# A change to a kernel

A Trainium2 kernel in raw Bass. Each change is traced through the code before it is run; then its result is given, and at the end why.

## The inputs

From the reference program:

~~~python
kernel_name = 'mk_gnn_resnorm_d4_gnn_r8_f93c7e'
~~~

The reference program's inputs, by name, type and shape:

~~~text
x: float32 [6250, 128]
src: int32 [106250]
dst: int32 [106250]
edge_type_40: int32 [106250]
L0_gnn_rFeatures: float32 [40, 128]
L0_gnn_relation_weights: float32 [40, 128, 128]
L0_gnn_loop_weight: float32 [128, 128]
L1_gnn_W: float32 [128, 256]
L1_gnn_att_src: float32 [4, 64]
L1_gnn_att_dst: float32 [4, 64]
L1_gnn_bias: float32 [256]
L1_gnn_fc_w: float32 [256, 128]
L1_gnn_fc_b: float32 [128]
L2_gnn_W_proj: float32 [128, 128]
L2_gnn_score_src: float32 [1, 4, 32]
L2_gnn_score_tgt: float32 [1, 4, 32]
L2_gnn_W_skip: float32 [128, 128]
L2_gnn_bias: float32 [128]
~~~

## The kernel

This version passes the check below. Parts that the changes do not touch are left out, as marked.

~~~python
import concourse.bass as bass
from concourse import mybir
from contextlib import ExitStack
fp32 = mybir.dt.float32
bf16 = mybir.dt.bfloat16
i32 = mybir.dt.int32
u8 = mybir.dt.uint8
ALU = mybir.AluOpType
ACT = mybir.ActivationFunctionType
AX = mybir.AxisListType
DVE_ENGINE = [mybir.EngineType.DVE]
PE_ENGINE = [mybir.EngineType.PE]
P = 128
D = 128
N = 6250
E = 106250
R = 40
HEADS = 4
F1 = 64
F2 = 32
CAPS, CD = 8, 16
ROUTINGS = 6
NT = -(-N // P)
NTP = NT + 1
NP = NTP * P
LAST = N - (NT - 1) * P
EJ = -(-E // P)
ELAST = E - (P - 1) * EJ
SU = 16
EJP = -(-EJ // SU) * SU
NCH = -(-(EJ + NT) // 16) * 16
CQ = 4
NQ = NCH // CQ
RING = 4
SLOTS = P * NCH
NPAIR = -(-((EJ + NT - 1 + NT) // 2) // 16) * 16
# ... lines 37 to 42 stand in the diff
            tiles.load(k + tiles.offset, 1)
        for off, fn in stages:
            if 0 <= k + off < count:
                fn(k + off, (k + off) % RING)
    first, last = 2, (count - 4) // RING
    for k in range(-4, first * RING):
        peeled(k)
    def turn(i):
        if tiles is not None:
            tiles.load(i * RING + tiles.offset, RING)
        for s in range(RING):
            for off, fn in stages:
                fn(i * RING + (s + off), (s + off) % RING)
    if straight:
        for i in range(first, last):
            turn(i)
    else:
        with eng.Fori(first, last) as i:
            turn(i)
    for k in range(last * RING, count + 4):
        peeled(k)
def gnn_resnorm_kernel(nc, x_in, src_in, dst_in, type_in, rfeat, relw, loopw,
                       w1, att_s, att_d, bias1, fcw, fcb,
                       wproj, sc_s, sc_t, wskip, bias2, out):
    ctx = ExitStack()
    with ctx:
        def sb(name, shape, dt, where=ctx):
            return where.enter_context(nc.sbuf_tensor(name, shape, dt))
        def sem(name, where=None):
            if where is None:
                return ctx.enter_context(nc.semaphore(name))
            where.sems.append(nc.alloc_semaphore(name))
            return where.sems[-1]
        class Phase(ExitStack):
            def __init__(self):
                super().__init__()
                self.sems = []
            def __exit__(self, *exc):
                if self.sems and exc[0] is None:
                    nc.clear_and_free_semaphores(self.sems)
                    nc.all_engine_barrier()
                return super().__exit__(*exc)
        s_tick = sem("waits_taken")
        ps = ctx.enter_context(nc.psum_tensor("ps", [P, 8, 512], fp32))
# ... lines 87 to 102 left out
        pair_tile = sb("pair_tile", [1, NPAIR], i32)
        pair_at = sb("pair_at", [1, NPAIR], i32)
        pair_ok = sb("pair_ok", [P, NPAIR, 2], fp32)
# ... lines 106 to 108 left out
        with Phase() as ph:
# ... lines 110 to 113 left out
            GRP = R * D // 512
            WRAP = 2
            UN = 4
# ... lines 117 to 152 left out
            pair_past = sb("pair_past", [NT, NPAIR + 1], fp32, ph)
            odd_past = sb("odd_past", [P, NPAIR + 1], fp32, ph)
            pair_tmp = sb("pair_tmp", [1, NPAIR], fp32, ph)
# ... lines 156 to 199 left out
            with nc.Block() as block:
                @block.sync
                def _(sp):
# ... lines 203 to 223 left out
                    flat = rfeat.rearrange("r d -> (r d)").unsqueeze(0)
                    sp.dma_start(rf_b[:, 0:R * D], flat.broadcast_to([P, R * D])).then_inc(s_w, 16)
                    sp.dma_start(rf_b[:, R * D:], flat[:, 0:WRAP * 512].broadcast_to([P, WRAP * 512])).then_inc(s_w, 16)
                    sp.wait_ge(s_w, 48)
                    for m in range(GROUPS):
                        sp.wait_ge(s_yc, m + 1)
                        for t, col, at, width in pieces(m):
                            sp.dma_start(y_view[t:t + 1, :, col:col + width].rearrange("t p w -> (t p) w"),
                                         y_out[:, m % YS, at:at + width]).then_inc(s_yo[m % YS], 16)
# ... lines 233 to 255 left out
                def _(dve):
                    v = nc.vector
                    n = [0]
                    def link(ins):
                        n[0] += 1
                        ins.then_inc(s_v, 1)
                        dve.wait_ge(s_v, n[0])
# ... lines 263 to 288 left out
                    link(v.scalar_tensor_tensor(out=tmp_f[:], in0=rank[:], scalar=float(R),
                                                in1=tmp_f[:], op0=ALU.mult, op1=ALU.add))
# ... lines 291 to 301 left out
                    link(v.tensor_tensor_scan(ends[:], onesf[:, 0:NT], nch_f[:], 0.0, ALU.mult, ALU.add))
                    link(v.tensor_tensor(run[:], ends[:], nch_f[:], ALU.subtract))
                    link(v.tensor_scalar(run[:], run[:], float(P), -1.0, ALU.mult, ALU.add))
                    link(v.tensor_tensor(base[:], ps[:, 6, 64:64 + NT], run[:], ALU.add))
                    v.nop().then_inc(s_base, 1)
                    def scan(t, a, b, out):
                        v.tensor_tensor_scan(out, one.broadcast_to([P, b - a]), eq[:, t, a:b], base[:, t:t + 1],
                                             ALU.mult, ALU.add).then_inc(s_scan, 1)
# ... lines 310 to 314 left out
                    def rows(a, b):
# ... lines 316 to 321 left out
                        link(v.scalar_tensor_tensor(out=rank[:, w], in0=tmp_f[:, w], scalar=float(NCH),
                                                    in1=rank[:, w], op0=ALU.mult, op1=ALU.add))
                        link(v.tensor_scalar(tmp_f[:, w], tile_b[:, w], float(NT), None, ALU.is_ge))
                        link(v.scalar_tensor_tensor(out=tmp_f[:, w], in0=own_row[:, w], scalar=float(SLOTS),
                                                    in1=tmp_f[:, w], op0=ALU.add, op1=ALU.mult))
# ... lines 327 to 371 left out
                    link(v.scalar_tensor_tensor(out=odd[:], in0=npr_f[:], scalar=2.0, in1=nch_f[:],
                                                op0=ALU.mult, op1=ALU.subtract))
                    v.tensor_tensor_scan(pair_ends[:], onesf[:, 0:NT], npr_f[:], 0.0, ALU.mult, ALU.add)\
# ... lines 375 to 378 left out
                    v.tensor_scalar(pair_past[:], chunk_no[:, 0:NPAIR + 1], pair_col[:, 0:1], None, ALU.is_ge)\
                     .then_inc(s_pp, 1)
                    dve.wait_ge(s_pt, 1)
                    link(v.tensor_copy(pair_tile[:], ps[0:1, 7, 0:NPAIR]))
                    link(v.tensor_copy(odd_past[:], ps[:, 0, 0:NPAIR + 1]))
                    v.nop().then_inc(s_free, 1)
                    link(v.scalar_tensor_tensor(out=pair_tmp[:], in0=chunk_no[0:1, 0:NPAIR], scalar=2.0,
                                                in1=odd_past[0:1, 0:NPAIR], op0=ALU.mult, op1=ALU.subtract))
                    link(v.tensor_scalar(pair_at[:], pair_tmp[:], float(NCH - 2), None, ALU.min))
                    link(v.memset(pair_ok[:], 1.0))
                    link(v.scalar_tensor_tensor(out=pair_ok[:, :, 1], in0=odd_past[:, 0:NPAIR], scalar=1.0,
                                                in1=odd_past[:, 1:NPAIR + 1], op0=ALU.add, op1=ALU.subtract))
                    dve.wait_ge(s_w, 48)
                    for m in range(GROUPS):
# ... lines 393 to 395 left out
                        at = UN * m % GRP * 512
                        v.tensor_tensor(y_out[:, m % YS, :],
                                        ps[:, m % 2 * UN:m % 2 * UN + UN, :].rearrange("p a w -> p (a w)"),
                                        rf_b[:, at:at + UN * 512], ALU.add).then_inc(s_yc, 1)
                @block.scalar
                def _(act):
                    for t in range(NA):
# ... lines 403 to 405 left out
                        nc.scalar.activation(junk[:], eq[:, t, :], ACT.Copy, accum_out=cnt[:, t:t + 1])\
                          .then_inc(s_cnt_a, 1)
                    for m in range(XG):
                        a, b = 4 * m, min(4 * m + 4, NTP)
                        act.wait_ge(s_xtp, m + 1)
                        nc.scalar.activation(x_t[:, a * P:b * P], ps[:, 6 + m % 2, 0:(b - a) * P], ACT.Copy)\
                          .then_inc(s_xt, 1)
                @block.tensor
                def _(pe):
# ... lines 415 to 444 left out
                    nc.tensor.matmul(ps[0:1, 7, 0:NPAIR], onesf[0:NT, 0:1], pair_past[:, 0:NPAIR],
                                     start=True, stop=True)
                    nc.tensor.matmul(ps[:, 0, 0:NPAIR + 1], odd_rows[:], pair_past[:], start=True, stop=True)\
# ... lines 448 to 513 left out
        class Tiles:
# ... lines 515 to 522 left out
            def __getitem__(self, at):
                s, c = at
                return self.regs[((s - self.offset) % RING) * CQ + c] if self.quads > 1 else self.regs[c]
        class TilesAhead:
# ... lines 527 to 537 left out
            def __getitem__(self, at):
                q, c = at
# ... lines 540 to 549 left out
        def normalizer(name, ph):
# ... lines 551 to 558 left out
            def dve_part(dve, link):
                v = nc.vector
                link(v.tensor_reduce(mean[:], x_sb[:], AX.X, ALU.add))
                link(v.tensor_scalar(mean[:], mean[:], 1.0 / D, None, ALU.mult))
# ... lines 563 to 566 left out
                v.tensor_scalar(var[:], var[:], 1.0 / D, 1e-5, ALU.mult, ALU.add).then_inc(s_var, 1)
                dve.wait_ge(s_std, 1)
                link(v.reciprocal(std[:], std[:]))
                link(v.tensor_tensor(x_sb[:], x_sb[:], std[:].unsqueeze(2).broadcast_to([P, NTP, D]), ALU.mult))
# ... lines 571 to 578 left out
            def link(ins):
                count[0] += 1
                ins.then_inc(s, 1)
                dve.wait_ge(s, base + count[0])
# ... lines 583 to 676 left out
        def dense_layer(name, ph, first, k, f, fc_in, fc_b, h_b, w_in, s_in, d_in, skip_in, skip_b,
# ... lines 678 to 730 left out
            with nc.Block() as block:
# ... lines 732 to 757 left out
                def _(dve):
                    v = nc.vector
                    link = linker(dve, s_l)
                    if first:
# ... lines 762 to 765 left out
                        link(v.reciprocal(den[:], den[:]))
                    else:
                        link(v.reciprocal(den[:], acc[:, :, k * D:k * D + HEADS]))
                    for a, b in PIECES:
                        if first:
                            v.tensor_tensor(feats[:, a:b, :], acc[:, a:b, 0:D],
                                            den[:, a:b, :].broadcast_to([P, b - a, D]), ALU.mult).then_inc(s_h, 1)
                        else:
                            v.tensor_tensor(feats[:, a:b, :].rearrange("p t (h f) -> p t h f", h=HEADS),
                                            acc[:, a:b, 0:k * D].rearrange("p t (h f) -> p t h f", h=HEADS),
                                            den[:, a:b, :].unsqueeze(3).broadcast_to([P, b - a, HEADS, k * D // HEADS]),
                                            ALU.mult).then_inc(s_h, 1)
# ... lines 778 to 781 left out
                    link(v.tensor_tensor(attw[:], att[:], wts[:, 0:hf].unsqueeze(1).broadcast_to([P, 2, hf]), ALU.mult))
# ... lines 783 to 793 left out
                    def centre(p):
# ... lines 795 to 797 left out
                        link(v.tensor_scalar(mean[:, a:b], mean[:, a:b], 1.0 / D, None, ALU.mult))
# ... lines 799 to 801 left out
                    def variance(p):
# ... lines 803 to 805 left out
                        v.tensor_scalar(var[:, a:b], var[:, a:b], 1.0 / D, 1e-5, ALU.mult, ALU.add).then_inc(s_var, 1)
                    def scale(p):
                        a, b = PIECES[p]
                        dve.wait_ge(s_std, p + 1)
                        link(v.reciprocal(std[:, a:b], std[:, a:b]))
                        dve.wait_ge(s_cen, p + 1)
                        v.tensor_tensor(x_sb[:, a:b, :], x_sb[:, a:b, :],
                                        std[:, a:b].unsqueeze(2).broadcast_to([P, b - a, D]), ALU.mult)\
# ... lines 814 to 864 left out
                def _(act):
                    def turned(g):
# ... lines 867 to 870 left out
                        for n in range(k):
                            out_ap = st_a[:, g % 2, n, 0:(b - a) * P]
                            in_ap = ps[:, turn_a[g % 2 * k + n], 0:(b - a) * P]
                            if first:
                                nc.scalar.activation(out_ap, in_ap, ACT.Copy).then_inc(s_sa, 1)
# ... lines 876 to 885 left out
                    def x_turned(g):
# ... lines 887 to 890 left out
                        nc.scalar.activation(st_b[:, g % 2, 0:(b - a) * P], ps[:, turn_b[g % 2], 0:(b - a) * P], ACT.Copy)\
# ... lines 892 to 970 left out
        def source_maximum(name, f, t_tab, keep_tab, most):
# ... lines 972 to 974 left out
            with Phase() as ph:
# ... lines 976 to 999 left out
                with nc.Block() as block:
# ... lines 1001 to 1026 left out
                    def _(dve):
# ... lines 1028 to 1039 left out
                        v.tensor_scalar(far[:], ident[:].unsqueeze(1).broadcast_to([P, HEADS, P]), -BIG, None,
                                        ALU.mult).then_inc(s_ini, 1)
# ... lines 1042 to 1064 left out
                    def _(act):
                        def pack(q, s):
# ... lines 1067 to 1069 left out
                            nc.scalar.activation(parts[:, s, :].rearrange("p (c w) -> p c w", w=HP),
                                                 ring[:, s].bitcast(bf16)[:, :, 2 * W:2 * RW], ACT.Copy)\
                              .then_inc(s_pack, 1)
                        def line(q, s):
# ... lines 1074 to 1076 left out
                            nc.scalar.activation(lines[:, s, :], turned(s), ACT.Copy).then_inc(s_line, 1)
# ... lines 1078 to 1101 left out
        def target_rows(name, ph, a_src, a_dst, most, exp_n, own):
# ... lines 1103 to 1107 left out
            with nc.Block() as block:
                @block.vector
                def _(dve):
# ... lines 1111 to 1115 left out
                    link(v.scalar_tensor_tensor(out=own[:], in0=own[:], scalar=0.2, in1=own[:],
                                                op0=ALU.mult, op1=ALU.max))
                    link(v.tensor_tensor(most[:], most[:], a_dst[:], ALU.add))
                    m = both[:, :, HEADS:2 * HEADS]
                    link(v.scalar_tensor_tensor(out=m, in0=most[:], scalar=0.2, in1=most[:],
                                                op0=ALU.mult, op1=ALU.max))
# ... lines 1122 to 1124 left out
                def _(act):
                    act.wait_ge(s_m, 1)
                    nc.scalar.activation(own[:], own[:], ACT.Exp).then_inc(s_g, 1)
        def attend_pairs(name, f, t_tab, keep_tab, exp_n, own):
# ... lines 1129 to 1132 left out
            NO = NPAIR // OP
            OC = 2 * OP
            ZR, HR, WR, MS = 4, 8, 2, 3
            HB_AHEAD = 2
            with Phase() as ph:
# ... lines 1138 to 1143 left out
                most_ok = sb(f"caps_{name}", [P, 2 * NPAIR], fp32, ph)
# ... lines 1145 to 1152 left out
                s_e = sem(f"exponentials_{name}", ph)
# ... lines 1154 to 1164 left out
                def hot_bytes(g, at):
                    return hb[:, g % HR].rearrange("p a c w -> p (a c) w")[:, :, at:at + P]
# ... lines 1167 to 1170 left out
                def score_of(g):
                    at = OC * 2 * HEADS
                    return ps[:, 6 + g % 2, at:at + OC * HEADS].rearrange("p (c h) -> p c h", h=HEADS)
                with nc.Block() as block:
# ... lines 1175 to 1202 left out
                    def _(pool):
                        for g in range(NO):
                            pool.wait_ge(s_e, g + 1)
                            if g >= MS:
                                pool.wait_ge(s_sum, (g - MS + 1) * OP)
                            nc.gpsimd.tensor_tensor(
                                msg[:, g % MS, :, 0:hf].rearrange("p c (h f) -> p c h f", f=f),
                                rows_of(g)[:, :, 0:hf].rearrange("p c (h f) -> p c h f", f=f),
                                msg[:, g % MS, :, hf:W].unsqueeze(3).broadcast_to([P, OC, HEADS, f]), ALU.mult)\
                              .then_inc(s_msg, 1)
                    @block.vector
                    def _(dve):
                        v = nc.vector
                        v.tensor_scalar(most_ok[:], pair_ok[:].rearrange("p a c -> p (a c)"), -1.0, BIG,
                                        ALU.add, ALU.mult).then_inc(s_ini, 1)
                        dve.wait_ge(s_ini, 1)
                        def sent(g):
                            dve.wait_ge(s_exp, g + 1)
                            if g >= 2:
                                dve.wait_ge(s_e, g - 1)
# ... lines 1223 to 1230 left out
                        def score_low(g):
                            dve.wait_ge(s_s, 6 * g + 2)
                            v.tensor_scalar(low[:, g % 2], score_of(g), 0.2, None, ALU.mult).then_inc(s_s, 1)
# ... lines 1234 to 1244 left out
                        def begin():
                            dve.wait_ge(s_own, 16)
                            a = acc[:, :, 0:hf].rearrange("p t (h f) -> p t h f", f=f)
                            v.tensor_tensor(a, a, own[:].unsqueeze(3).broadcast_to([P, NTP, HEADS, f]), ALU.mult)\
# ... lines 1249 to 1283 left out
                        dve.wait_ge(s_acc, NPAIR)
                    @block.scalar
                    def _(act):
                        def widen(g):
# ... lines 1288 to 1290 left out
                            nc.scalar.activation(wide[:, g % WR], hot_bytes(g, 0), ACT.Copy).then_inc(s_wide, 1)
                        def exponential(g):
# ... lines 1293 to 1295 left out
                            nc.scalar.activation(msg[:, g % MS, :, hf:W], score_of(g), ACT.Exp).then_inc(s_e, 1)
                        def hot(g):
                            if g >= WR:
                                act.wait_ge(s_sum, (g - 1) * OP)
                            nc.scalar.activation(hots[:, g % WR], hot_bytes(g, P), ACT.Copy).then_inc(s_hot, 1)
# ... lines 1301 to 1338 left out
        def attend_batches(name, f, t_tab, a_dst, last_neg, top_neg):
# ... lines 1340 to 1342 left out
            BC = 16
            NB = NCH // BC
            ZR, HR, WR, NR = 3, 3, 2, 4
            GROUPS = ((0, 3), (3, 6), (6, 9), (9, 12), (12, 14), (14, 16))
            NG = len(GROUPS)
            with Phase() as ph:
# ... lines 1349 to 1377 left out
                s_e = sem(f"exponentials_{name}", ph)
# ... lines 1379 to 1382 left out
                def sums(c):
                    bank, at = (c // 3, c % 3) if c < 12 else (4 + (c - 12) // 2, c % 2)
                    return ps[:, bank, at * W:(at + 1) * W]
# ... lines 1386 to 1397 left out
                with nc.Block() as block:
# ... lines 1399 to 1416 left out
                    def _(dve):
# ... lines 1418 to 1426 left out
                        def scores(b):
# ... lines 1428 to 1435 left out
                            if b >= WR:
                                dve.wait_ge(s_e, b - WR + 1)
                            v.tensor_scalar(low[:, b % WR], sent, 0.2, None, ALU.mult).then_inc(s_sc, 1)
# ... lines 1439 to 1450 left out
                        def messages(b):
                            dve.wait_ge(s_f, b + 1)
                            for c0 in range(0, BC, BC // 2):
                                c = slice(c0, c0 + BC // 2)
                                v.tensor_tensor(
# ... lines 1456 to 1458 left out
                                    .broadcast_to([P, BC // 2, HEADS, f]), ALU.mult)\
                                 .then_inc(s_m, 1)
                        tiles = TilesAhead(DVE_ENGINE)
                        def add(b, n):
                            dve.wait_ge(s_sum, NG * b + n + 1)
                            s = b % NR
                            for c in range(*GROUPS[n]):
                                at = b * BC + c
                                tile = tiles[at // CQ, at % CQ]
                                a = acc[:, bass.ds(tile, 1), 0:W].rearrange("p t w -> p (t w)")
                                if at:
                                    dve.wait_ge(s_acc, at)
                                if c == 0:
                                    v.scalar_tensor_tensor(out=a, in0=a, scalar=fade[:, s:s + 1], in1=sums(c),
                                                           op0=ALU.mult, op1=ALU.add).then_inc(s_acc, 1)
                                else:
                                    v.tensor_tensor(a, sums(c), a, ALU.add).then_inc(s_acc, 1)
                                if at:
                                    dve.wait_ge(s_last, at)
# ... lines 1478 to 1494 left out
                        at = (NB - 1) % NR
                        v.tensor_copy(top_neg[:], neg[:, at:at + 1]).then_inc(s_l, 1)
                    @block.scalar
                    def _(act):
                        def widen(b):
# ... lines 1500 to 1502 left out
                            nc.scalar.activation(wide[:, b % WR], hb[:, b % HR, :, 0:P], ACT.Copy).then_inc(s_wide, 1)
                        def shift(b):
                            s, before = b % NR, (b - 1) % NR
                            act.wait_ge(s_bc, b + 1)
                            nc.scalar.activation(neg[:, s:s + 1], spread(b), ACT.Copy, scale=-1.0).then_inc(s_neg, 1)
                            act.wait_ge(s_neg, b + 1)
                            nc.scalar.activation(fade[:, s:s + 1], neg[:, before:before + 1], ACT.Exp,
# ... lines 1510 to 1512 left out
                            nc.scalar.activation(factors(b).rearrange("p (c h) -> p c h", h=HEADS), low[:, b % WR], ACT.Exp,
                                                 bias=neg[:, s:s + 1]).then_inc(s_f, 1)
                            nc.scalar.activation(msg[:, b % WR, :, hf:W], low[:, b % WR], ACT.Exp,
                                                 bias=neg[:, s:s + 1]).then_inc(s_e, 1)
                        def hot(b):
                            if b >= WR:
                                act.wait_ge(s_sum, NG * (b - WR + 1))
                            nc.scalar.activation(hots[:, b % WR], hb[:, b % HR, :, P:2 * P], ACT.Copy).then_inc(s_hot, 1)
# ... lines 1521 to 1528 left out
                    def _(pe):
                        tiles = TilesAhead(PE_ENGINE)
                        pe.wait_ge(s_ini, 1)
                        def expand(b):
# ... lines 1533 to 1536 left out
                            for c in range(BC):
                                at = b * BC + c
                                last = nc.tensor.matmul(
                                    expanded(b)[:, c * HW:(c + 1) * HW], wide[:, b % WR, c, :],
                                    exp_n[:, bass.ds(tiles[at // CQ, at % CQ], 1), :, :].rearrange("p t k w -> p (t k w)"),
# ... lines 1542 to 1550 left out
                        def totals(b):
                            pe.wait_ge(s_hot, b + 1)
                            for n, (c0, c1) in enumerate(GROUPS):
                                if c0 == 0:
                                    pe.wait_ge(s_e, b + 1)
# ... lines 1556 to 1598 left out
        with Phase() as l2:
# ... lines 1600 to 1607 left out
            with Phase() as ph:
# ... lines 1609 to 1614 left out
                with nc.Block() as block:
                    @block.vector
                    def _(dve):
# ... lines 1618 to 1621 left out
                        link(v.tensor_tensor(den[:], acc[:, :, D:D + HEADS], rf, ALU.mult))
                        link(v.tensor_scalar(den[:], den[:], 1e-16, None, ALU.add))
                        link(v.reciprocal(den[:], den[:]))
                        link(v.tensor_tensor(den[:], den[:], rf, ALU.mult))
                        a = acc[:, :, 0:D]
                        link(v.tensor_tensor(a.rearrange("p t (h f) -> p t h f", f=F2),
                                             a.rearrange("p t (h f) -> p t h f", f=F2),
                                             den[:].unsqueeze(3).broadcast_to([P, NTP, HEADS, F2]), ALU.mult))
# ... lines 1630 to 1637 left out
                    def _(act):
                        nc.scalar.activation(last_neg[:], last_neg[:], ACT.Exp, bias=top_neg[:, 0:1], scale=-1.0)\
                          .then_inc(s_rf, 1)
                        act.wait_ge(s_low, 1)
                        nc.scalar.activation(low[:], low[:], ACT.Exp).then_inc(s_ex, 1)
# ... lines 1643 to 1645 left out
        with Phase() as l3:
# ... lines 1647 to 1650 left out
            nrm = sb("nrm", [P, NTP * CAPS], fp32, l3)
            def capsule_norm(dve, link, src, dst, s_from, s_to, base):
# ... lines 1653 to 1658 left out
                link(v.reciprocal(nrm[:], nrm[:]))
                link(v.tensor_tensor(dst[:].rearrange("p t (k c) -> p (t k) c", c=CD),
                                     src[:].rearrange("p t (k c) -> p (t k) c", c=CD),
                                     nrm[:].unsqueeze(2).broadcast_to([P, NTP * CAPS, CD]), ALU.mult))
# ... lines 1663 to 1685 left out
            def first_round(name):
                OC = 8
                NO = NCH // OC
                ZR, WR = 5, 2
                with Phase() as ph:
# ... lines 1691 to 1695 left out
                    prod = sb(f"prod_{name}", [P, OC * CAPS, CD], fp32, ph)
                    dot = sb(f"dot_{name}", [P, 2, OC * CAPS], fp32, ph)
                    ex = sb(f"ex_{name}", [P, 2, OC * CAPS], fp32, ph)
                    share = sb(f"share_{name}", [P, 2, OC * CAPS], fp32, ph)
                    tot = sb(f"tot_{name}", [P, 2, OC], fp32, ph)
# ... lines 1701 to 1708 left out
                    s_dot = sem(f"dots_{name}", ph)
                    s_e = sem(f"exponentials_{name}", ph)
                    s_p = sem(f"inverses_{name}", ph)
# ... lines 1712 to 1723 left out
                    with nc.Block() as block:
# ... lines 1725 to 1754 left out
                        def _(dve):
                            v = nc.vector
                            tiles = TilesAhead(DVE_ENGINE)
                            def product(g):
                                dve.wait_ge(s_z[g % ZR], rows_gathered(g))
                                dve.wait_ge(s_exp, g + 1)
                                if g >= 1:
                                    dve.wait_ge(s_dot, g)
                                up = ps[:, 2 * (g % 2):2 * (g % 2) + 2, :].rearrange("p b (c d) -> p (b c) d", d=D)
                                v.tensor_tensor(prod[:].rearrange("p (c k) d -> p c (k d)", k=CAPS), up, z[:, g % ZR],
                                                ALU.mult).then_inc(s_prod, 1)
                            def reduce(g):
                                dve.wait_ge(s_prod, g + 1)
                                if g >= 2:
                                    dve.wait_ge(s_e, g - 1)
                                v.tensor_reduce(dot[:, g % 2, :], prod[:], AX.X, ALU.add).then_inc(s_dot, 1)
                            def total_share(g):
                                dve.wait_ge(s_e, g + 1)
                                v.tensor_reduce(tot[:, g % 2, :], ex[:, g % 2, :].rearrange("p (c k) -> p c k", k=CAPS),
                                                AX.X, ALU.add).then_inc(s_p, 1)
                            def share_inverse(g):
                                dve.wait_ge(s_p, 2 * g + 1)
                                v.reciprocal(tot[:, g % 2, :], tot[:, g % 2, :]).then_inc(s_p, 1)
                            def shares(g):
                                dve.wait_ge(s_p, 2 * g + 2)
                                if g >= 2:
                                    dve.wait_ge(s_msg, g - 1)
                                v.tensor_tensor(share[:, g % 2, :].rearrange("p (c k) -> p c k", k=CAPS),
                                                ex[:, g % 2, :].rearrange("p (c k) -> p c k", k=CAPS),
                                                tot[:, g % 2, :].unsqueeze(2).broadcast_to([P, OC, CAPS]), ALU.mult)\
                                 .then_inc(s_share, 1)
                            def message(g):
# ... lines 1787 to 1789 left out
                                v.tensor_tensor(
                                    msg[:, g % WR].rearrange("p c (k d) -> p c k d", d=CD),
                                    z[:, g % ZR].rearrange("p c (k d) -> p c k d", d=CD),
                                    share[:, g % 2, :].rearrange("p (c k) -> p c k", k=CAPS).unsqueeze(3)
                                    .broadcast_to([P, OC, CAPS, CD]), ALU.mult).then_inc(s_msg, 1)
                            def add(g, c):
                                if c == 0:
                                    dve.wait_ge(s_sum, g + 1)
                                at = g * OC + c
                                if at:
                                    dve.wait_ge(s_acc, at)
                                t = u_sum[:, bass.ds(tiles[at // CQ, at % CQ], 1), :].rearrange("p t w -> p (t w)")
# ... lines 1802 to 1837 left out
                        def _(act):
                            for begun in u_sums:
                                nc.scalar.activation(begun[:], unit[:], ACT.Copy).then_inc(s_u, 1)
                            def widen(g):
# ... lines 1842 to 1844 left out
                                nc.scalar.activation(wide[:, g % WR], hb[:, g % ZR, :, 0:P], ACT.Copy).then_inc(s_wide, 1)
                            def exponential(g):
                                act.wait_ge(s_dot, g + 1)
                                if g >= 2:
                                    act.wait_ge(s_share, g - 1)
                                nc.scalar.activation(ex[:, g % 2, :], dot[:, g % 2, :], ACT.Exp).then_inc(s_e, 1)
                            def hot(g):
                                if g >= WR:
                                    act.wait_ge(s_sum, g - WR + 1)
                                nc.scalar.activation(hots[:, g % WR], hb[:, g % ZR, :, P:2 * P], ACT.Copy).then_inc(s_hot, 1)
# ... lines 1855 to 1865 left out
                        @block.tensor
                        def _(pe):
                            tiles = TilesAhead(PE_ENGINE)
                            def expand(g):
                                pe.wait_ge(s_wide, g + 1)
                                if g >= 2:
                                    pe.wait_ge(s_prod, g - 1)
                                for c in range(OC):
                                    at = g * OC + c
                                    last = nc.tensor.matmul(
                                        ps[:, 2 * (g % 2) + c // 4, c % 4 * D:(c % 4 + 1) * D], wide[:, g % WR, c, :],
                                        unit[:, bass.ds(tiles[at // CQ, at % CQ], 1), :].rearrange("p t w -> p (t w)"),
                                        start=True, stop=True)
                                last.then_inc(s_exp, 1)
                            def total(g):
                                pe.wait_ge(s_msg, g + 1)
                                pe.wait_ge(s_hot, g + 1)
                                if g >= 2:
                                    pe.wait_ge(s_acc, (g - 1) * OC)
                                for c in range(OC):
                                    last = nc.tensor.matmul(
                                        ps[:, 4 + 2 * (g % 2) + c // 4, c % 4 * D:(c % 4 + 1) * D], hots[:, g % WR, c, :],
                                        msg[:, g % WR, c, :], start=True, stop=True)
                                last.then_inc(s_sum, 1)
                            for k in range(-2, NO):
                                if k + 2 < NO:
                                    expand(k + 2)
                                    if k % 2 and (k + 3) * OC < NCH:
                                        tiles.load((k + 3) // 2)
                                if k >= 0:
                                    total(k)
            def later_rounds(name, rounds):
                OP = 4
                NO = NPAIR // OP
                OC = 2 * OP
                ZR, WR = 6, 2
                parts = [(0, 13), (13, 26), (26, 38), (38, NTP)]
                with Phase() as ph:
                    zo = sb(f"zo_{name}", [P, ZR, OP, 2, ZW], fp32, ph)
                    wide = sb(f"wide_{name}", [P, WR, OC, P], fp32, ph)
                    hots = sb(f"hots_{name}", [P, WR, OC, P], fp32, ph)
# ... lines 1907 to 1913 stand in the diff
                    s_ok = sem(f"pair_flags_{name}", ph)
                    s_wide = sem(f"hot_widened_{name}", ph)
                    s_hot = sem(f"hot_{name}", ph)
                    s_exp = sem(f"u_expanded_{name}", ph)
                    s_prod = sem(f"products_{name}", ph)
                    s_half = sem(f"half_sums_{name}", ph)
                    s_dot = sem(f"dots_{name}", ph)
                    s_e = sem(f"exponentials_{name}", ph)
                    s_p = sem(f"inverses_{name}", ph)
                    s_share = sem(f"shares_{name}", ph)
                    s_msg = sem(f"messages_{name}", ph)
                    s_sum = sem(f"summed_{name}", ph)
                    s_acc = sem(f"added_{name}", ph)
                    s_l = sem(f"arithmetic_{name}", ph)
                    s_sq = sem(f"squares_{name}", ph)
                    s_ss = sem(f"square_sums_{name}", ph)
                    s_rt = sem(f"roots_{name}", ph)
                    s_go = sem(f"round_ready_{name}", ph)
                    s_u = sem(f"sums_begun_{name}", ph)
                    flat = ps[:, 6:8, :].rearrange("p b w -> p (b w)")
                    RESETS = 10
                    def inverse(g):
                        at = 2 * NPAIR + g % 2 * OC
                        return flat[:, at:at + OC]
                    def loaded_pairs(g):
                        return (g // ZR + 1) * (OP * 16)
                    def z_of(g):
                        return zo[:, g % ZR, :, :, 0:D].rearrange("p a c w -> p (a c) w")
                    def hot_bytes(g, turned):
                        b = zo[:, g % ZR].rearrange("p a c w -> p (a c) w").bitcast(u8)
                        at = 4 * D + (0 if turned else P)
                        return b[:, :, at:at + P]
                    def sums_of(r):
                        return u_sums[(r + 1) % 2]
                    def norms(a, b):
                        return nrm[:, a * CAPS:b * CAPS]
                    def capsules(big, a, b):
                        return big[:, a:b, :].rearrange("p t (k c) -> p (t k) c", c=CD)
                    def registers(engine, table, o, most):
                        return nc.values_load_multi_w_load_instructions(
                            table[0:1, o * OP:min(o + 4, NO) * OP], engines=engine, min_val=0, max_val=most,
                            skip_runtime_bounds_check_because="a bucket or a chunk number, bounded where the table is made")[1]
                    with nc.Block() as block:
                        @block.sync
                        def _(sp):
                            for g in range(rounds * NO):
                                o = g % NO
                                if o % 4 == 0:
                                    places = registers([mybir.EngineType.SP], pair_at, o, NCH - 2)
                                if g >= ZR:
                                    sp.wait_ge(s_msg, g - ZR + 1)
                                    sp.wait_ge(s_hot, g - ZR + 1)
                                for a in range(OP):
                                    sp.dma_start(zo[:, g % ZR, a],
                                                 zo_tab[:, bass.ds(places[o % 4 * OP + a], 2), :])\
                                      .then_inc(s_z[g % ZR], 16)
                        @block.gpsimd
                        def _(pool):
                            def message(g):
                                pool.wait_ge(s_share, g + 1)
                                if g >= WR:
                                    pool.wait_ge(s_sum, g - 1)
                                nc.gpsimd.tensor_tensor(
                                    msg[:, g % WR].rearrange("p c (k d) -> p c k d", d=CD),
                                    z_of(g).rearrange("p c (k d) -> p c k d", d=CD),
                                    share[:, g % 2, :].rearrange("p (c k) -> p c k", k=CAPS).unsqueeze(3)
                                    .broadcast_to([P, OC, CAPS, CD]), ALU.mult).then_inc(s_msg, 1)
                            def fold(g):
                                pool.wait_ge(s_prod, g + 1)
                                nc.gpsimd.tensor_tensor(prod[:, :, 0:CD // 2], prod[:, :, 0:CD // 2],
                                                        prod[:, :, CD // 2:CD], ALU.add).then_inc(s_half, 1)
                            for r in range(rounds):
                                for k in range(-1, NO + 1):
                                    if k >= 1:
                                        message(r * NO + k - 1)
                                    if k + 1 < NO:
                                        fold(r * NO + k + 1)
                        @block.vector
                        def _(dve):
# ... lines 1993 to 2000 stand in the diff
                                if g >= 1:
                                    dve.wait_ge(s_dot, g)
                                up = ps[:, 2 * (g % 2):2 * (g % 2) + 2, :].rearrange("p b (c d) -> p (b c) d", d=D)
                                v.tensor_tensor(prod[:].rearrange("p (c k) d -> p c (k d)", k=CAPS), up, z_of(g),
                                                ALU.mult).then_inc(s_prod, 1)
                            def reduce(g):
                                dve.wait_ge(s_half, g + 1)
                                if g >= 2:
                                    dve.wait_ge(s_e, g - 1)
# ... lines 2010 to 2032 stand in the diff
                                    dve.wait_ge(s_sum, g + 1)
                                if g or a:
                                    dve.wait_ge(s_acc, g * OP + a)
                                t = sums_of(r)[:, bass.ds(tiles[g % NO % 4 * OP + a], 1), :].rearrange("p t w -> p (t w)")
                                v.tensor_tensor(t, ps[:, 4 + g % 2, a * D:(a + 1) * D], t, ALU.add)\
                                 .then_inc(s_acc, 1)
                            for r in range(rounds):
                                for k in range(-1, NO + 2):
                                    g, late = r * NO + k, r * NO + k - 2
                                    now, behind = 0 <= k < NO, k >= 2
                                    if behind and (k - 2) % 4 == 0:
                                        tiles = next_tiles
                                    if now:
                                        reduce(g)
                                    if r >= 1 and k == 2:
                                        dve.wait_ge(s_u, r * RESETS)
                                    if behind:
                                        add(r, late, 0)
                                    if k + 1 < NO:
                                        product(g + 1)
                                    if 0 <= k - 1 < NO and (k - 1) % 4 == 0:
                                        next_tiles = registers(DVE_ENGINE, pair_tile, k - 1, NT)
                                    if behind:
                                        add(r, late, 1)
                                    if now:
                                        total_share(g)
                                    if behind:
                                        add(r, late, 2)
                                    if now:
                                        share_inverse(g)
# ... lines 2063 to 2069 stand in the diff
                                    dve.wait_ge(s_sq, 4 * r + n + 1)
                                    v.tensor_reduce(norms(a, b), capsules(u, a, b), AX.X, ALU.add).then_inc(s_ss, 1)
                                for n, (a, b) in enumerate([(parts[0][0], parts[1][1]), (parts[2][0], parts[3][1])]):
                                    dve.wait_ge(s_rt, 2 * r + n + 1)
                                    link(v.tensor_scalar(norms(a, b), norms(a, b), 1e-12, None, ALU.max))
                                    link(v.reciprocal(norms(a, b), norms(a, b)))
                                    v.tensor_tensor(capsules(u, a, b), capsules(sums_of(r), a, b),
                                                    norms(a, b).unsqueeze(2).broadcast_to([P, (b - a) * CAPS, CD]),
                                                    ALU.mult).then_inc(s_go, 1)
                            dve.wait_ge(s_go, 2 * rounds)
                        @block.scalar
                        def _(act):
                            def widen(g):
                                act.wait_ge(s_z[g % ZR], loaded_pairs(g))
                                if g >= WR:
                                    act.wait_ge(s_exp, g - 1)
# ... lines 2086 to 2095 stand in the diff
                                nc.scalar.activation(hots[:, g % WR], hot_bytes(g, False), ACT.Copy).then_inc(s_hot, 1)
                            def reset(r, n):
# ... lines 2098 to 2103 stand in the diff
                                if r >= 1:
                                    act.wait_ge(s_go, 2 * r)
                                widen(r * NO + 2)
                                for k in range(NO):
                                    g = r * NO + k
                                    exponential(g)
                                    if k + 3 < NO or (k + 3 < NO + 2 and r + 1 < rounds):
                                        widen(g + 3)
                                    hot(g)
                                    if 4 <= k < 4 + RESETS and r + 1 < rounds:
                                        reset(r, k - 4)
                                act.wait_ge(s_acc, (r + 1) * NPAIR)
                                for a, b in parts:
                                    nc.scalar.activation(u[:, a:b, :], sums_of(r)[:, a:b, :], ACT.Square).then_inc(s_sq, 1)
                                for n, (a, b) in enumerate([(parts[0][0], parts[1][1]), (parts[2][0], parts[3][1])]):
                                    act.wait_ge(s_ss, 4 * r + 2 * n + 2)
                                    nc.scalar.activation(norms(a, b), norms(a, b), ACT.Sqrt).then_inc(s_rt, 1)
                        @block.tensor
                        def _(pe):
                            def expand(g, tiles):
                                pe.wait_ge(s_wide, g + 1)
                                if g >= 2:
                                    pe.wait_ge(s_prod, g - 1)
                                for c in range(OC):
                                    last = nc.tensor.matmul(
                                        ps[:, 2 * (g % 2) + c // 4, c % 4 * D:(c % 4 + 1) * D], wide[:, g % WR, c, :],
                                        u[:, bass.ds(tiles[g % NO % 4 * OP + c // 2], 1), :].rearrange("p t w -> p (t w)"),
                                        start=True, stop=True)
                                last.then_inc(s_exp, 1)
                            def total(g):
                                pe.wait_ge(s_msg, g + 1)
                                pe.wait_ge(s_hot, g + 1)
                                if g >= 2:
                                    pe.wait_ge(s_acc, (g - 1) * OP)
                                for c in range(OC):
                                    last = nc.tensor.matmul(
                                        ps[:, 4 + g % 2, c // 2 * D:(c // 2 + 1) * D], hots[:, g % WR, c, :],
                                        msg[:, g % WR, c, :], start=c % 2 == 0, stop=c % 2 == 1)
                                last.then_inc(s_sum, 1)
                            for r in range(rounds):
                                if r >= 1:
# ... lines 2145 to 2195 left out
~~~

## The check

Each version is built for the chip and then run in the instruction-level simulator with its race detector on. The run must end, and the outputs must be finite and agree with the reference within bounds. A version can fail by a data race, a semaphore race, a deadlock, NaN or inf, wrong values, a read of memory that it has not written, or a refusal by the build. The simulator fills memory that was never written with NaN and refuses most reads of bytes that still belong to an earlier tile. The race detector takes semaphore waits and drains, with what follows from them, as order. Queue order serves between TensorE's matmuls and transposes, except in the row-tile case below; on another engine it does not order a compute instruction's write after an earlier compute instruction's read, whatever the distance. It also counts as data races, when nothing orders them, two engines on one PSUM bank and 32-partition quadrant, reads included; two matmuls from different row tiles of one tiling mode into one bank and quadrant; and two Pool instructions in which different Q7 cores both read or both write the same 16 partitions, the cores being counted from each operand's start partition. A wait on an engine's compute instruction covers its earlier compute instructions. Most reads of SBUF or PSUM bytes last written under another tensor's name are refused, padding included.

## Change 1, to the kernel above

~~~diff
--- before.py
+++ after.py
@@ -37,6 +37,7 @@
 ZW = D + 2 * P // 4
 SPLIT_W = 3 * HEADS // 2
 BIG = 1e30
+HUGE = 3e38
 def sweep(eng, stages, tiles=None, count=NQ, straight=False):
     def peeled(k):
         if tiles is not None and 0 <= k + tiles.offset < count:
@@ -1907,7 +1908,7 @@
                     msg = sb(f"msg_{name}", [P, WR, OC, D], fp32, ph)
                     prod = sb(f"prod_{name}", [P, OC * CAPS, CD], fp32, ph)
                     dot = sb(f"dot_{name}", [P, 2, OC * CAPS], fp32, ph)
-                    ex = sb(f"ex_{name}", [P, 2, OC * CAPS], fp32, ph)
+                    ex = sb(f"ex_{name}", [P, 2, OC, CAPS + 1], fp32, ph)
                     share = sb(f"share_{name}", [P, 2, OC * CAPS], fp32, ph)
                     tot = sb(f"tot_{name}", [P, 2, OC], fp32, ph)
                     s_z = [sem(f"pairs_in_{name}_{s}", ph) for s in range(ZR)]
@@ -1993,8 +1994,8 @@
                             v = nc.vector
                             link = linker(dve, s_l)
                             ok = pair_ok[:].rearrange("p a c -> p (a c)")
-                            link(v.tensor_copy(flat[:, 0:512], ok[:, 0:512]))
-                            link(v.tensor_copy(flat[:, 512:2 * NPAIR], ok[:, 512:2 * NPAIR]))
+                            for a, b in ((0, 512), (512, 2 * NPAIR)):
+                                v.tensor_scalar(flat[:, a:b], ok[:, a:b], -HUGE, HUGE, ALU.mult, ALU.add).then_inc(s_ok, 1)
                             def product(g):
                                 dve.wait_ge(s_z[g % ZR], loaded_pairs(g))
                                 dve.wait_ge(s_exp, g + 1)
@@ -2010,23 +2011,18 @@
                                 v.tensor_reduce(dot[:, g % 2, :], prod[:, :, 0:CD // 2], AX.X, ALU.add).then_inc(s_dot, 1)
                             def total_share(g):
                                 dve.wait_ge(s_e, g + 1)
-                                v.tensor_reduce(tot[:, g % 2, :], ex[:, g % 2, :].rearrange("p (c k) -> p c k", k=CAPS),
+                                v.tensor_reduce(tot[:, g % 2, :], ex[:, g % 2],
                                                 AX.X, ALU.add).then_inc(s_p, 1)
                             def share_inverse(g):
-                                dve.wait_ge(s_p, 3 * g + 1)
-                                v.reciprocal(tot[:, g % 2, :], tot[:, g % 2, :]).then_inc(s_p, 1)
-                            def flagged(g):
-                                dve.wait_ge(s_p, 3 * g + 2)
-                                at = g % NO * OC
-                                v.tensor_tensor(inverse(g), flat[:, at:at + OC], tot[:, g % 2, :], ALU.mult)\
-                                 .then_inc(s_p, 1)
+                                dve.wait_ge(s_p, 2 * g + 1)
+                                v.reciprocal(inverse(g), tot[:, g % 2, :]).then_inc(s_p, 1)
                             def shares(g):
-                                dve.wait_ge(s_p, 3 * g + 3)
+                                dve.wait_ge(s_p, 2 * g + 2)
                                 if g >= 2:
                                     dve.wait_ge(s_msg, g - 1)
                                 v.tensor_tensor(share[:, g % 2, :].rearrange("p (c k) -> p c k", k=CAPS),
                                                 inverse(g).unsqueeze(2).broadcast_to([P, OC, CAPS]),
-                                                ex[:, g % 2, :].rearrange("p (c k) -> p c k", k=CAPS), ALU.mult)\
+                                                ex[:, g % 2, :, 0:CAPS], ALU.mult)\
                                  .then_inc(s_share, 1)
                             def add(r, g, a):
                                 if a == 0:
@@ -2063,7 +2059,6 @@
                                     if behind:
                                         add(r, late, 3)
                                     if now:
-                                        flagged(g)
                                         shares(g)
                                 dve.wait_ge(s_acc, (r + 1) * NPAIR)
                                 for n, (a, b) in enumerate(parts):
@@ -2086,10 +2081,14 @@
                                 nc.scalar.activation(wide[:, g % WR], hot_bytes(g, True), ACT.Copy)\
                                   .then_inc(s_wide, 1)
                             def exponential(g):
-                                act.wait_ge(s_dot, g + 1)
                                 if g >= 2:
                                     act.wait_ge(s_share, g - 1)
-                                nc.scalar.activation(ex[:, g % 2, :], dot[:, g % 2, :], ACT.Exp).then_inc(s_e, 1)
+                                at = g % NO * OC
+                                nc.scalar.activation(ex[:, g % 2, :, CAPS], flat[:, at:at + OC], ACT.Copy)
+                                act.wait_ge(s_dot, g + 1)
+                                nc.scalar.activation(ex[:, g % 2, :, 0:CAPS],
+                                                     dot[:, g % 2, :].rearrange("p (c k) -> p c k", k=CAPS), ACT.Exp)\
+                                  .then_inc(s_e, 1)
                             def hot(g):
                                 if g >= WR:
                                     act.wait_ge(s_sum, g - 1)
@@ -2098,6 +2097,7 @@
                                 a, b = n * NTP // RESETS, (n + 1) * NTP // RESETS
                                 nc.scalar.activation(sums_of(r - 1)[:, a:b, :], unit[:, a:b, :], ACT.Copy)\
                                   .then_inc(s_u, 1)
+                            act.wait_ge(s_ok, 2)
                             widen(0)
                             widen(1)
                             for r in range(rounds):
~~~

### Trace

1. Hunks in order.
- Constant `HUGE = 3e38`.
- `ex` becomes `[P, 2, OC, CAPS + 1]` = [128, 2, 8, 9] fp32.
- The two DVE copies into `flat` (PSUM banks 6 and 7) become `tensor_scalar` with `-HUGE`, `HUGE`; they lose `link` on `s_l` and each increments `s_ok`.
- `total_share` reduces over 9 columns; `share_inverse` writes `inverse(g)` in PSUM; `flagged` goes; `s_p` counts 2 per group; `shares` reads `ex[..., 0:CAPS]`.
- The call `flagged(g)` is removed.
- ACT `exponential` gains a Copy from `flat[:, at:at + OC]` into `ex[:, g % 2, :, CAPS]`; the `s_dot` wait moves below it.
- ACT waits `s_ok >= 2` before `widen(0)`.

2. Constants. NT = ceil(6250/128) = 49, EJ = ceil(106250/128) = 831. NPAIR: (831+49-1+49)//2 = 464 = 29·16, so NPAIR = 464. With OP = 4, NO = 116, OC = 8, 2·NPAIR = 928 = NO·OC. `flat` has 1024 columns: 0..511 in bank 6, 512..1023 in bank 7. `inverse(g)` starts at `2 * NPAIR + g % 2 * OC` = 928 or 936, so columns 928..943, all in bank 7, all 128 partitions.

3. Which bank the new Copy reads. `at = g % NO * OC`. For g = 0: columns 0..7, bank 6. g = 1: 8..15. g = 63: 504..511, still bank 6. g = 64: 512..519, bank 7. g = 115: 920..927, bank 7. So for g % 116 >= 64 ACT reads bank 7, in all four quadrants.

4. Initial flags and `s_ok`. Both writes increment `s_ok` by 1 from the same engine; ACT waits for the full 2 before any work, so its first read of `flat` follows both writes, under the name `ps`. The operands are fp32 SBUF in, fp32 PSUM out, which VectorE may write. The removed links carried waits on `s_l`: the old DVE reader of the flags, `flagged`, is gone too. The first later DVE write to bank 7, `share_inverse(0)`, follows `s_p >= 1`, from `total_share(0)`, behind `s_e >= 1`, behind ACT's `s_ok` wait. `linker` counts its own links, so later `s_l` waits shift together. Other uses of `s_ok` are not in the printed lines.

5. Values. `pair_ok` is 1.0 in column 0 of each pair and `odd_past[j] + 1 - odd_past[j+1]` in column 1, meant as 0 or 1. Flag 1: -3e38 + 3e38 = 0. Flag 0: 0 + 3e38 = 3e38, below the fp32 maximum 3.4e38. The total for a good chunk is the sum of eight exponentials plus 0; for a bad chunk about 3e38, whose reciprocal is about 3.3e-39, finite whether kept subnormal or flushed. Shares of a bad chunk become about 1e-38 in place of 0. No inf arises from these lines, and the difference is negligible.

6. `s_p` counting. Per group: `total_share` gives 2g+1, `share_inverse` waits 2g+1 and gives 2g+2, `shares` waits 2g+2. g = 0: 1, 2; g = 64: 129, 130; g = 115: 231, 232; round 1 continues with g = 116: 233, 234. One engine increments, and each wait names the newest increment, so the counts match.

7. `ex` slots. The Copy for g overwrites column 8 of slot g % 2, read last by `total_share(g-2)`. `act.wait_ge(s_share, g - 1)` stands before it and means `shares(g-2)` is complete, which covers the earlier `total_share(g-2)`. The Copy has no increment, but the Exp after it gives `s_e` = g+1, and a wait on an engine's compute instruction covers its earlier compute instructions; `total_share(g)` waits for that. Copy and Exp write disjoint columns (8 against 0..7). All nine columns of slot 0 are written before `total_share(0)`, and of slot 1 before `total_share(1)`. Shapes: out [128, 8] with step 9, in [128, 8]; reduce in [128, 8, 9], out [128, 8].

8. `tot` and `inverse` reuse on DVE. `total_share(g)` overwrites `tot` read by `share_inverse(g-2)`; the wait `s_p >= 2(g-1)+1` in `share_inverse(g-1)` came earlier and covers count 2g-2. `share_inverse(g)` overwrites what `shares(g-2)` read; `s_e >= g+1` follows ACT's `s_share >= g-1`, which orders it. `shares` has one PSUM input, `inverse(g)`, with `ex` in SBUF.

9. Is the Copy ordered against DVE's accesses to bank 7? DVE order in trip k, g = r·NO + k: `reduce(g)`, add 0, `product(g+1)`, add 1, `total_share(g)`, add 2, `share_inverse(g)`, add 3, `shares(g)`. The bank 7 accesses are the write in `share_inverse` and the read in `shares`, in every trip.
Take g = 64. Waits ACT has taken before Copy(64):
- `s_share >= 63`: `shares(62)` complete, so `share_inverse(62)` and `shares(62)` are ordered before.
- In `exponential(63)`, `s_dot >= 64`: `reduce(63)`, which stands before `share_inverse(63)` in trip 63.
- `widen(66)` in trip 63: `s_exp >= 65`, `expand(64)`, which waited `s_prod >= 63`, `product(62)`, from trip 61. Its `s_z` wait leads through SP to `s_msg >= 61`, `message(60)`, `shares(60)`.
- `hot(63)`: `s_sum >= 62`, `total(61)`, behind `message(61)` and `shares(61)`, and `s_acc >= 240`, adds of group 59. PE's trip order is left out, but no wait printed for `expand` or `total` up to these indices names group 63's shares.
- `reset` runs only for k = 4..13.
None reaches `share_inverse(63)` or `shares(63)`.

10. The other direction. `share_inverse(63)` follows `s_p >= 127`, `total_share(63)`, `s_e >= 64`, Exp(63), which comes before Copy(64) on ACT. `shares(63)` waits `s_p >= 128` and `s_msg >= 62`. The first DVE wait that covers Copy(64) is `s_e >= 65` in `total_share(64)`, one trip later. The wait `s_dot >= 65` would have placed the Copy after `reduce(64)`; the diff puts that wait below the Copy. So Copy(64), reading columns 512..519 of bank 7, is unordered with the DVE write and read of columns 936..943 of bank 7. The Trainium skill, "PSUM — Partial Sum Buffer", states that ScalarE and VectorE on one bank and quadrant collide even at disjoint columns and even read against read; the check counts the same pairing as a data race. In time as well, both start shortly after Exp(63) ends.

11. Trips before 64 and other banks. For g % 116 < 64 the Copy reads bank 6, which DVE touches only in the opening write covered by `s_ok`. PE writes banks 0..3 in `expand` and 4..5 in `total`. No new wait forms a cycle: `s_ok` comes from DVE's first two instructions, and the other ACT waits keep their values.

12. Weighing. Build legality, semaphore counts, first writes and values close in steps 4 to 8. The fault of steps 9 and 10 rests on missing order, not on timing, so it is present on every schedule: first at g = 64 of round 0, and again for each g % 116 from 64 to 115. The version is expected to fail by a PSUM bank 7 conflict between ACT's new Copy and DVE's `share_inverse` and `shares` of the previous group, reported as a data race.

Verdict before the run: it fails with a data race (chance of passing: 6 in 100).

### Result

The version failed with a data race.

~~~text
PsumBankConflict: PSUM bank conflict (core 0): DVE WRITE(ps) and the earlier Activation READ(ps) both use PSUM bank 7, partitions 0-31, and nothing orders them: the earlier instruction is Activation instruction #1858 and engine DVE is only synchronized with Activation instructions through #1855.
Prior Instruction I-172272 : ACT Activation wait:S[shares_r2]>=63 out=[dt.float32@ex_r2_set+8:[[144, 128], [9, 8]]] in=[dt.float32@ps_set+3584:[[4096, 128], [1, 8]], 0, 1, 0] func=ActivationFunctionType.Copy 
Current Instruction I-142986 : DVE Reciprocal wait:S[inverses_r2]>=127 out=[dt.float32@ps_set+4008:[[4096, 128], [1, 8]]] in=[dt.float32@tot_r2_set+8:[[16, 128], [1, 8]]]  update:S[inverses_r2]++1
~~~

## Trying a fix

Steps 9 and 10 found this. The message's Activation READ at ps+3584, behind shares_r2 >= 63, is Copy(64); the DVE Reciprocal at ps+4008, behind inverses_r2 >= 127, is `share_inverse(63)`. The repair must wait for `s_dot` at `g + 1` before the Copy.

~~~diff
--- before.py
+++ after.py
@@ -2084,7 +2084,7 @@
                                 if g >= 2:
                                     act.wait_ge(s_share, g - 1)
+                                act.wait_ge(s_dot, g + 1)
                                 at = g % NO * OC
                                 nc.scalar.activation(ex[:, g % 2, :, CAPS], flat[:, at:at + OC], ACT.Copy)
-                                act.wait_ge(s_dot, g + 1)
                                 nc.scalar.activation(ex[:, g % 2, :, 0:CAPS],
                                                      dot[:, g % 2, :].rearrange("p (c k) -> p c k", k=CAPS), ACT.Exp)\
~~~

`s_dot >= g + 1` means `reduce(g)` is complete, and DVE issues it after `share_inverse(g-1)` and `shares(g-1)`. The next bank 7 access, `share_inverse(g)`, follows `total_share(g)`, whose `s_e >= g + 1` covers Copy(g). No count changes, and Exp already needed this wait, so no new cycle arises. What remains is a fault hidden behind the first, such as the bad chunks' values near 3e38 or a left-out use of the banks; that risk looks small. Chance of passing: 93 in 100.

The patched version passed the check.

The pass confirms that `s_dot` at `g + 1`, placed before the Copy, orders it against DVE's bank 7 accesses in the simulator; the patched version was not run on a chip. The patch cures the fault and keeps the ninth column. The try's "must" is too strong: by the printed lines, a wait for `s_share` at `g` before the Copy would also place it after `shares(g-1)`; that variant was not run. It gives up the Copy's freedom to run before `reduce(g)` ends, also for the groups whose flags lie in bank 6, where the conflict does not arise.

## Why change 1 failed

The rule comes from the Trainium skill, "PSUM — Partial Sum Buffer": two engines on one bank and quadrant need order, even at disjoint columns. Before the change `inverse(g)` was in bank 7 as well, protected because, in the printed lines, only DVE touched `flat`.

A chip is exposed too: by that page an overlap raises `PSUM_COLLISION` and can corrupt the read, while a write that collides only with a read was measured to land intact.

The trace in hindsight. Steps 9 and 10 decided it. Step 9's "in every trip" is false: `share_inverse` and `shares` run for k = 0..115, not for k = -1, 116 or 117. Step 9 rested on PE's left-out trip order and step 4 on unprinted uses of `s_ok`; the message shows that neither ordered the pair. Step 10's "both start shortly after Exp(63) ends" was a guess, as `widen(66)` and `hot(63)` precede the Copy. The conflict with the read in `shares(63)` went unreported; the moved wait closes it too, since `reduce(64)` comes after `shares(63)` on DVE. The patched version keeps `HUGE` and the flags in `flat`, and its pass supports steps 4 and 5 in the simulator.

To carry over. When a change moves a PSUM read or write to another engine, work out the bank for each index range and list what other engines do in that bank and quadrant, disjoint columns included. Then check which waits stand above the new access, and above the other engines' accesses to that bank and quadrant, and which instruction each one reaches.
